# A change to a kernel

A Trainium2 kernel in raw Bass for eight cores. Each change is traced through the code before it is run; then its result is given, and at the end why.

## The inputs

From the reference program:

~~~python
kernel_name = 'mk_seq_preln_d1_jaxref_2048_5c7816'
def setup_inputs(seed: int = 0):
    np.random.seed(seed)
    _w = jnp.asarray
    def _L0_attn_setup():
        import jax, jax.numpy as jnp
        import numpy as np
        B, S, H = (2, 2048, 2048)
        NH, HD = (16, H // 16)
        WINDOW = 1024
        THETA = 10000.0
        EPS = 1e-06
        def rmsnorm(x, w):
            var = jnp.mean(jnp.square(x), axis=-1, keepdims=True)
            return x * jax.lax.rsqrt(var + EPS) * w
        def rope(x, cos, sin):
            d2 = x.shape[-1] // 2
            x1, x2 = (x[..., :d2], x[..., d2:])
            c = cos[None, :, None, :]
            s = sin[None, :, None, :]
            return jnp.concatenate([x1 * c - x2 * s, x2 * c + x1 * s], axis=-1)
        key = jax.random.key(seed)
        k1, k2, k3 = jax.random.split(key, 3)
        sc = 1.0 / np.sqrt(H)
        return {'hidden_states': jax.random.normal(k1, (B, S, H), dtype=jnp.float32), 'Wqkv': jax.random.normal(k2, (H, 3 * H), dtype=jnp.float32) * sc, 'q_norm_w': jnp.ones((H,), dtype=jnp.float32), 'k_norm_w': jnp.ones((H,), dtype=jnp.float32), 'Wo': jax.random.normal(k3, (H, H), dtype=jnp.float32) * sc}
    _L0_attn_in = _L0_attn_setup()
    def _L0_ffn_setup():
        import jax, jax.numpy as jnp
        import numpy as np
        def ternary_quantize(t, threshold, scale):
            return jnp.where(t > threshold, scale, jnp.where(t < -threshold, -scale, 0.0)).astype(t.dtype)
        key = jax.random.key(seed)
        k1, k2, k3 = jax.random.split(key, 3)
        B, S, D = (4, 4096, 2048)
        x = jax.random.normal(k1, (B, S, D), dtype=jnp.float32)
        weight = jax.random.normal(k2, (D, D), dtype=jnp.float32) * 0.02
        rram_variation = jax.random.normal(k3, (D, D), dtype=jnp.float32) * 0.05
        return {'x': x, 'weight': weight, 'rram_variation': rram_variation}
    _L0_ffn_in = _L0_ffn_setup()
    _d = {
        "L0_attn_hidden_states": _L0_attn_in["hidden_states"],
        "L0_attn_Wqkv": _L0_attn_in["Wqkv"],
        "L0_attn_q_norm_w": _L0_attn_in["q_norm_w"],
        "L0_attn_k_norm_w": _L0_attn_in["k_norm_w"],
        "L0_attn_Wo": _L0_attn_in["Wo"],
        "L0_ffn_weight": _L0_ffn_in["weight"],
        "L0_ffn_rram_variation": _L0_ffn_in["rram_variation"],
    }
    _x0 = _d["L0_attn_hidden_states"]
    _d["L0_attn_hidden_states"] = jax.random.normal(jax.random.fold_in(jax.random.key(seed), 1), (1, 8192, 2048), dtype=_x0.dtype)
    del _x0
    return _d
~~~

## The kernel

This version passes the check below. Parts that the changes do not touch are left out, as marked.

~~~python
import numpy as np
import ml_dtypes
import concourse.bass as bass
import concourse.mybir as mybir
from concourse.bass_utils import run_bass_kernel_spmd
F32 = mybir.dt.float32
BF16 = mybir.dt.bfloat16
AF = mybir.ActivationFunctionType
ALU = mybir.AluOpType
bfdt = ml_dtypes.bfloat16
NCORES = 8
S, D = 8192, 2048
NH = 16
NT = 16
NQ = 8
LN_EPS = 1e-5
RMS_EPS = 1e-6
THETA = 10000.0
NEG = -1e30
V0, Q0, K0, V1, V2, V3, END = 0, 16, 48, 112, 128, 144, 160
BLOCKS = ([(8, V0, Q0)] + [(c, Q0 + 8 * c, Q0 + 8 * (c + 1)) for c in range(4)]
          + [(4 + c, K0 + 16 * c, K0 + 16 * (c + 1)) for c in range(4)]
          + [(9, V1, V2), (10, V2, V3), (11, V3, END)])
HEADS = [12, 13, 14, 15, 0, 1, 2, 3, 4, 5, 6, 7, 8, 9, 10, 11]
POS = {h: p for p, h in enumerate(HEADS)}
VLAG = 1
NSTEP = NH * NQ
NFF = 64
NFF_B = 44
NFF_K = 52
LATE_LOAD_AT = {V1 + 18: 28, V1 + 20: 29, V1 + 23: 30, V1 + 25: 31}
LATE_STORE_AT = {V1 + 19: 13, V1 + 24: 14, V1 + 29: 15}
FF_LATE = {3: 52, 4: 53, 5: 54, 6: 55, 8: 56, 9: 57, 10: 58, 11: 59, 13: 60, 14: 61, 15: 62, 16: 63}
FF_AT = {}
ROPEQ_AT = {}
def plan():
    slots = []
    for c in range(4):
        slots += [Q0 + 8 * c + o for o in ((1, 3, 5, 7) if c % 2 == 0 else (2, 4, 6))]
    for p in range(NH):
        ROPEQ_AT[53 + 36 * p // 15] = p
    for g in range(53, 96):
        if g not in ROPEQ_AT:
            slots += [g] * (2 if g in (91, 93, 95) else 1)
    slots += [97, 98, 100, 102, 103, 105, 107, 108]
    assert len(slots) == NFF_K and sum(g < 96 for g in slots) == NFF_B
    for u, g in enumerate(slots):
        FF_AT.setdefault(g, []).append(u)
plan()
def build_nc():
    nc = bass.Bass("TRN2", target_bir_lowering=False)
    x_d = nc.dram_tensor("x_all", [NT * 128, D], F32, kind="ExternalInput").ap()
    wqkv_d = nc.dram_tensor("wqkv", [12, 128, 8192], F32, kind="ExternalInput").ap()
    wo_d = nc.dram_tensor("wo", [4, 128, 8192], F32, kind="ExternalInput").ap()
    wfT_d = nc.dram_tensor("wfT", [4, 128, 8192], F32, kind="ExternalInput").ap()
    rrT_d = nc.dram_tensor("rrT", [4, 128, 8192], F32, kind="ExternalInput").ap()
    qkw_d = nc.dram_tensor("qkw", [128, 2 * NH], F32, kind="ExternalInput").ap()
    cos_d = nc.dram_tensor("cosT", [128, 2048], F32, kind="ExternalInput").ap()
    sin_d = nc.dram_tensor("sinT", [128, 2048], F32, kind="ExternalInput").ap()
    role_d = nc.dram_tensor("role", [1, 1], mybir.dt.int32, kind="ExternalInput").ap()
    mask_d = nc.dram_tensor("mask", [128, 1280], BF16, kind="ExternalInput").ap()
    y_d = nc.dram_tensor("y", [NQ * 128, D], F32, kind="ExternalOutput").ap()
    vhbm = nc.dram_tensor("vhbm", [3, 128, 8192], BF16, kind="Internal").ap()
    qhbm = nc.dram_tensor("qhbm", [NH, 128, 1024], BF16, kind="Internal").ap()
    ffhbm = nc.dram_tensor("ffhbm", [4, 128, 8192], BF16, kind="Internal").ap()
    ident_dram = nc.inline_tensor(np.eye(128, dtype=bfdt), name="ident_c")
    ones_dram = nc.inline_tensor(np.ones((128, 128), dtype=bfdt), name="ones_c")
    bias_np = np.tile(np.array([LN_EPS, RMS_EPS, 128.0 * RMS_EPS], dtype=np.float32)[None, :], (128, 1))
    bias_dram = nc.inline_tensor(bias_np, name="bias_c")
    def sb(name, shape, dtype):
        return nc.alloc_sbuf_tensor(name, shape, dtype).ap()
    RA = sb("RA", [128, 32768], BF16)
    RB = sb("RB", [128, 32768], BF16)
    RC = sb("RC", [128, 16384], BF16)
    RW = sb("RW", [128, 16384], BF16)
    stg = sb("stg", [128, 4096], BF16)
    sq = sb("sq", [128, 1024], F32)
    tmp = sb("tmp", [128, 1024], BF16)
    ident = sb("ident", [128, 128], BF16)
    ones = sb("ones", [128, 128], BF16)
    qkw = sb("qkw_s", [128, 2 * NH], F32)
    bias = sb("bias", [128, 3], F32)
    bnst = sb("bnst", [128, 48], F32)
# ... lines 84 to 90 left out
    thr = sb("thr", [128, 4], F32)
    role = sb("role_s", [1, 1], mybir.dt.int32)
    ps = nc.alloc_psum_tensor("ps", [128, 4096], F32).ap()
    psb = ps.bitcast(BF16)
# ... lines 95 to 97 left out
    RA32, RB32, RC32, RW32 = (r.bitcast(F32) for r in (RA, RB, RC, RW))
    stg32 = stg.bitcast(F32)
    def xslot(t):
        return RB32[:, 2048 * (t % 4):2048 * (t % 4 + 1)]
    def xln(t):
        return RB[:, 16384 + 2048 * (t % 2):16384 + 2048 * (t % 2 + 1)]
    def xlnT(d, tok, n):
        return RA[:, 2048 * d + tok:2048 * d + tok + n]
    def rows(region, width, off, stride, n, m):
        return bass.AP(region.tensor, off, [[width, 128], [stride, n], [1, m]])
    def bank(b):
        return ps[:, 512 * b:512 * (b + 1)]
    def bankb(b, n):
        return psb[:, 1024 * b:1024 * b + n]
    def wslot(b):
        return RW[:, 8192 * (b % 2):8192 * (b % 2 + 1)]
    def kT(h, tok, n):
        return RB[:, 2048 * h + tok:2048 * h + tok + n]
    def qT(p, tok, n):
        return RC[:, 1024 * p + tok:1024 * p + tok + n]
    def vstg(n):
        return stg[:, 512 * (n % 4):512 * (n % 4 + 1)]
    QACC = [3, 4]
    KACC = [6, 7, 3, 4]
    ONESB = [5, 5, 5, 6, 7, 5]
    q_hl = [RB[:, 16384 + 512 * i:16384 + 512 * (i + 1)] for i in range(4)]
    q_root = [RB32[:, 8192 + 512 * i:8192 + 512 * (i + 1)] for i in range(2)]
    q_rawc, q_raws = RB32[:, 9216:10240], RB32[:, 10240:11264]
    q_cos, q_sin = RB[:, 22528:23552], RB[:, 23552:24576]
    k_hl = ([tmp[:, 512 * i:512 * (i + 1)] for i in range(2)] + [sq.bitcast(BF16)[:, 1024 + 512 * i:1536 + 512 * i] for i in range(2)]
            + [stg[:, 2048 + 512 * i:2048 + 512 * (i + 1)] for i in range(4)])
    k_rawc, k_raws = RC32[:, 4096:6144], RC32[:, 6144:8192]
    k_cos, k_sin = RC[:, 4096:6144], RC[:, 6144:8192]
    def sqs(n):
        return sq[:, 512 * (n % 2):512 * (n % 2 + 1)]
    def fw(k):
        if k < NFF_B // 2:
            return RB32[:, 12288 + 1024 * (k % 2):12288 + 1024 * (k % 2 + 1)]
        return RC32[:, 4096 + 1024 * (k % 2):4096 + 1024 * (k % 2 + 1)]
    def fr(k):
        if k < NFF_B // 2:
            return RB32[:, 14336 + 1024 * (k % 2):14336 + 1024 * (k % 2 + 1)]
        return RC32[:, 6144 + 1024 * (k % 2):6144 + 1024 * (k % 2 + 1)]
    def fo(u):
        if u >= NFF_K:
            return stg[:, 2048 + 512 * (u % 4):2048 + 512 * (u % 4 + 1)]
        return stg[:, 512 * (u % 8):512 * (u % 8 + 1)]
    mask_first, mask_last, mask_all = RW[:, 0:128], RW[:, 128:256], RW[:, 256:1280]
    def sm(n):
        c = 4672 + 1152 * (n % 2)
        return RW32[:, c:c + 1152]
    sqb = sq.bitcast(BF16)
    def prob(n):
        if n % 3 == 2:
            return sqb[:, 0:1152]
        return RW[:, 13952 + 1152 * (n % 3):13952 + 1152 * (n % 3 + 1)]
    def pT(n):
        return stg[:, 1152 * (n % 2):1152 * (n % 2 + 1)]
    VBASE = [0, 8192, 24576]
    def vtile(h, t):
        c, o = h // 4, 128 * (h % 4)
        if c == 3:
            return RC[:, 8192 + 512 * t + o:8192 + 512 * t + o + 128]
        return RA[:, VBASE[c] + 512 * t + o:VBASE[c] + 512 * t + o + 128]
    def scores(n):
        return ps[:, 0:1152] if n % 2 == 0 else ps[:, 1408:2560]
    WOB = [24576, 0, 8192, 16384]
    def x2(j, c0, n):
        return RA32[:, 2048 * j + c0:2048 * j + c0 + n]
    def xq(j):
        return stg[:, 2048 * (j % 2):2048 * (j % 2 + 1)]
    def ffw(c, d):
        if c < 2:
            return RW[:, 8192 * c + 512 * d:8192 * c + 512 * (d + 1)]
        return RB[:, 8192 * (c - 2) + 512 * d:8192 * (c - 2) + 512 * (d + 1)]
    def sem(name):
        return nc.alloc_semaphore(name)
    c_in = [sem(f"c_in{i}") for i in range(5)]
    x_in = [sem(f"x_in{i}") for i in range(4)]
    ln_bn, ln_aggr, ln_std, ln_rcp, ln_rs, ln_out = (sem(n) for n in ("ln_bn", "ln_aggr", "ln_std", "ln_rcp", "ln_rs", "ln_out"))
    xt6_pe, xt7_pe, xt6_out, xt7_out = (sem(n) for n in ("xt6_pe", "xt7_pe", "xt6_out", "xt7_out"))
    w_in = [[sem(f"w_in{s}{k}") for k in range(4)] for s in range(2)]
    pj_mm, pj_free = sem("pj_mm"), sem("pj_free")
    v0_spill = [sem(f"v0_spill{i}") for i in range(4)]
    v_spill = [sem(f"v_spill{i}") for i in range(4)]
    rms_acc, hl_out, ones_mm, rms_std, tab = (sem(n) for n in ("rms_acc", "hl_out", "ones_mm", "rms_std", "tab"))
    rms_rcp = sem("rms_rcp")
    qtab_in = [sem("qtab_in0"), sem("qtab_in1")]
    ktab_in = [sem(f"ktab_in{i}") for i in range(4)]
    q_rope, k_rope = sem("q_rope"), sem("k_rope")
    q_spill = [sem("q_spill0"), sem("q_spill1")]
    rope_t, rope_m = sem("rope_t"), sem("rope_m")
    fw_in = [sem(f"fw_in{i}") for i in range(2)]
    fr_in = [sem(f"fr_in{i}") for i in range(2)]
    ff_gt, ff_lt, ff_out = sem("ff_gt"), sem("ff_lt"), sem("ff_out")
    ff_spill = [sem(f"ff_spill{i}") for i in range(2)]
    mask_in = sem("mask_in")
    q_back = [sem(f"q_back{i}") for i in range(2)]
    v_back = [sem(f"v_back{i}") for i in range(3)]
    s_mm, s_max, p_exp, p_rcp, p_out = (sem(n) for n in ("s_mm", "s_max", "p_exp", "p_rcp", "p_out"))
    t5_pe, t6_pe, t5_out, t6_out, pv_mm, o_out = (sem(n) for n in ("t5_pe", "t6_pe", "t5_out", "t6_out", "pv_mm", "o_out"))
    wo_in = [sem(f"wo_in{i}") for i in range(4)]
    xr_in = [sem(f"xr_in{i}") for i in range(8)]
    ff_back = [sem(f"ff_back{i}") for i in range(4)]
    wo_mm, x2_out, l2_bn, l2_aggr, l2_std, l2_thr, l2_gt, xq_out = (
        sem(n) for n in ("wo_mm", "x2_out", "l2_bn", "l2_aggr", "l2_std", "l2_thr", "l2_gt", "xq_out"))
    xq5_pe, xq6_pe, xqT_out, ff_mm, y_res = (sem(n) for n in ("xq5_pe", "xq6_pe", "xqT_out", "ff_mm", "y_res"))
    y_out = [sem("y_out0"), sem("y_out1")]
    with nc.Block() as block:
        @block.sync
        def _(e):
            e.dma_start(out=bias[:], in_=bias_dram.ap()).then_inc(c_in[0], 16)
            e.dma_start(out=xslot(0), in_=x_d[0:128, :]).then_inc(x_in[0], 16)
            e.dma_start(out=ident[:], in_=ident_dram.ap()).then_inc(c_in[1], 16)
            e.dma_start(out=xslot(1), in_=x_d[128:256, :]).then_inc(x_in[1], 16)
            e.dma_start(out=ones[:], in_=ones_dram.ap()).then_inc(c_in[2], 16)
            e.dma_start(out=qkw[:], in_=qkw_d).then_inc(c_in[3], 16)
            e.dma_start(out=role[:], in_=role_d).then_inc(c_in[4], 16)
            e.wait_ge(w_in[0][2], 16)
            for t in range(2, NT):
                if t >= 4:
                    e.wait_ge(ln_out, t - 3)
                e.dma_start(out=xslot(t), in_=x_d[128 * t:128 * (t + 1), :]).then_inc(x_in[t % 4], 16)
            def ff_load(k):
                c, i = divmod(k, 8)
                if k >= 2:
                    e.wait_ge(ff_out, 2 * k - 2)
                e.dma_start(out=fw(k), in_=wfT_d[c][:, 1024 * i:1024 * (i + 1)]).then_inc(fw_in[k % 2], 16)
                e.dma_start(out=fr(k), in_=rrT_d[c][:, 1024 * i:1024 * (i + 1)]).then_inc(fr_in[k % 2], 16)
            def ff_store(q, half):
                e.wait_ge(ff_out, 4 * q + 4)
                e.dma_start(out=ffhbm[q // 4][:, 2048 * (q % 4):2048 * (q % 4 + 1)],
                            in_=stg[:, 2048 * half:2048 * (half + 1)]).then_inc(ff_spill[q % 2], 16)
            ff_load(0)
            ff_load(1)
            e.wait_ge(xt7_pe, NT)
            e.dma_start(out=q_rawc, in_=cos_d[:, 1024:2048]).then_inc(qtab_in[0], 16)
            e.dma_start(out=q_raws, in_=sin_d[:, 1024:2048]).then_inc(qtab_in[1], 16)
            for g in range(Q0, V1):
                for u in FF_AT.get(g, []):
                    if u % 2 and u // 2 + 2 < NFF_K // 2:
                        if u // 2 + 2 == NFF_B // 2:
                            e.wait_ge(q_spill[1], 16 * 8)
                        ff_load(u // 2 + 2)
                    if u % 4 == 3:
                        ff_store(u // 4, u // 4 % 2)
                if g in ROPEQ_AT:
                    p = ROPEQ_AT[g]
                    if p >= 4:
                        e.wait_ge(q_rope, p + 1)
                        e.dma_start(out=qhbm[p], in_=qT(p, 0, 1024)).then_inc(q_spill[p // 8], 16)
            e.wait_ge(ff_out, NFF_K)
            for g in range(V1, V3):
                c, t = 1 + (g - V1) // 16, g % 16
                e.wait_ge(pj_free, g + 1)
                e.dma_start(out=vhbm[c][:, 512 * t:512 * (t + 1)], in_=vstg(g)).then_inc(v_spill[g % 4], 16)
                if g < V1 + 4:
                    s = slice(512 * t, 512 * (t + 1))
                    e.dma_start(out=k_rawc[:, s], in_=cos_d[:, s]).then_inc(ktab_in[t], 16)
                    e.dma_start(out=k_raws[:, s], in_=sin_d[:, s]).then_inc(ktab_in[t], 16)
                if g == V1 + 15:
                    e.wait_ge(tab, 12)
                    ff_load(NFF_K // 2)
                    ff_load(NFF_K // 2 + 1)
                if g in LATE_LOAD_AT:
                    ff_load(LATE_LOAD_AT[g])
                if g in LATE_STORE_AT:
                    ff_store(LATE_STORE_AT[g], 1)
            e.wait_ge(pj_mm, V3)
            e.dma_start(out=RW[:, 0:1280], in_=mask_d).then_inc(mask_in, 16)
            e.wait_ge(k_rope, 32)
            e.dma_start(out=rows(RC, 16384, 4096, 1024, 4, 1024),
                        in_=bass.AP(qhbm.tensor, 4 * 131072, [[1024, 128], [131072, 4], [1, 1024]])).then_inc(q_back[0], 16)
            e.wait_ge(pj_mm, END)
            for i in range(4):
                e.wait_ge(v0_spill[i], 16 * 4)
                e.wait_ge(v_spill[i], 16 * 8)
            for c, n in ((0, 4), (1, 18)):
                e.wait_ge(pv_mm, n)
                e.dma_start(out=RA[:, VBASE[c]:VBASE[c] + 8192], in_=vhbm[c]).then_inc(v_back[c], 16)
            e.wait_ge(pv_mm, 32)
            e.dma_start(out=rows(RC, 16384, 8192, 1024, 8, 1024),
                        in_=bass.AP(qhbm.tensor, 8 * 131072, [[1024, 128], [131072, 8], [1, 1024]])).then_inc(q_back[1], 16)
            e.wait_ge(pv_mm, 48)
            e.dma_start(out=RA[:, VBASE[2]:VBASE[2] + 8192], in_=vhbm[2]).then_inc(v_back[2], 16)
            for j in (4, 5):
                e.dma_start(out=x2(j, 0, 2048), in_=x_d[1024 + 128 * j:1152 + 128 * j, :]).then_inc(xr_in[j], 16)
            for c, j0 in ((0, 0), (1, 2), (2, 6)):
                e.wait_ge(pv_mm, 64 + 32 * c)
                for j in (j0, j0 + 1):
                    e.dma_start(out=x2(j, 0, 2048), in_=x_d[1024 + 128 * j:1152 + 128 * j, :]).then_inc(xr_in[j], 16)
            for i in range(2):
                e.wait_ge(ff_spill[i], 16 * 8)
            e.dma_start(out=RW[:, 0:8192], in_=ffhbm[0]).then_inc(ff_back[0], 16)
            e.dma_start(out=RW[:, 8192:16384], in_=ffhbm[1]).then_inc(ff_back[1], 16)
            e.wait_ge(wo_mm, 32)
            e.dma_start(out=RB[:, 0:8192], in_=ffhbm[2]).then_inc(ff_back[2], 16)
            e.dma_start(out=RB[:, 8192:16384], in_=ffhbm[3]).then_inc(ff_back[3], 16)
            for n in range(32):
                c, j = divmod(n, NQ)
                e.wait_ge(y_res, n + 1)
                e.dma_start(out=y_d[128 * j:128 * (j + 1), 512 * c:512 * (c + 1)],
                            in_=sq[:, 512 * (n % 2):512 * (n % 2 + 1)]).then_inc(y_out[n % 2], 16)
            e.wait_ge(y_out[0], 16 * 16)
            e.wait_ge(y_out[1], 16 * 16)
        @block.gpsimd
        def _(e):
            def w_load(b):
                c, g0, g1 = BLOCKS[b]
                if b >= 2:
                    e.wait_ge(pj_mm, BLOCKS[b - 2][2] + (6 if b == 9 else 0))
                for k in range(4):
                    e.dma_start(out=wslot(b)[:, 2048 * k:2048 * (k + 1)],
                                in_=wqkv_d[c][:, 2048 * k:2048 * (k + 1)]).then_inc(w_in[b % 2][k], 16)
            w_load(0)
            for t in range(NT):
                if t == 10:
                    e.wait_ge(ln_out, 13)
                    w_load(1)
                e.wait_ge(pj_free, t + 1)
                e.dma_start(out=vhbm[0][:, 512 * t:512 * (t + 1)], in_=vstg(t)).then_inc(v0_spill[t % 4], 16)
            for b in range(2, 12):
                w_load(b)
            def wo_load(c, k):
                e.dma_start(out=RB[:, WOB[c] + 2048 * k:WOB[c] + 2048 * (k + 1)],
                            in_=wo_d[c][:, 2048 * k:2048 * (k + 1)]).then_inc(wo_in[c], 16)
            for n in range(NSTEP):
                e.wait_ge(p_rcp, n + 1)
                e.tensor_scalar(out=prob(n), in0=prob(n), scalar1=rinv[:, n % 2:n % 2 + 1], scalar2=1.0, op0=ALU.mult,
                                op1=ALU.mult).then_inc(p_out, 1)
                if n >= 36 and n % 32 in (4, 8, 12, 16):
                    c = n // 32 - 1
                    e.wait_ge(s_mm, 32 * (c + 1))
                    wo_load(c, n % 32 // 4 - 1)
                if n in (106, 114, 122):
                    k = (n - 106) // 8
                    e.wait_ge(s_mm, 8 * (13 + k))
                    wo_load(3, k)
            e.wait_ge(s_mm, NSTEP)
            wo_load(3, 3)
        @block.tensor
        def _(e):
            e.wait_ge(c_in[1], 16)
            def w_wait(b, k):
                e.wait_ge(w_in[b % 2][k], 16 * (b // 2 + 1))
            def bank_free(g):
                if g >= 3:
                    e.wait_ge(pj_free, g - 2)
            def v_group(b, g, t):
                bank_free(g)
                for d in range(16):
                    if t == 0 and d % 4 == 0:
                        w_wait(b, d // 4)
                    m = e.matmul(bank(g % 3), xlnT(d, 128 * t, 128), wslot(b)[:, 512 * d:512 * (d + 1)],
                                 start=(d == 0), stop=(d == 15))
                m.then_inc(pj_mm, 1)
            def qk_group(b, g, hh, tok, first):
                bank_free(g)
                for d in range(16):
                    if first and d % 4 == 0:
                        w_wait(b, d // 4)
                    m = e.matmul(bank(g % 3), wslot(b)[:, 512 * d + 128 * hh:512 * d + 128 * (hh + 1)],
                                 xlnT(d, tok, 512), start=(d == 0), stop=(d == 15))
                m.then_inc(pj_mm, 1)
            def sum_rows(n, hl):
                if n == 0:
                    e.wait_ge(c_in[2], 16)
                e.wait_ge(hl_out, 2 * (n + 1))
                if n in (1, 2):
                    e.wait_ge(rms_std, n)
                if n == 5:
                    e.wait_ge(rms_std, 3)
                e.matmul(bank(ONESB[n]), ones[:], hl[0], start=True, stop=False)
                e.matmul(bank(ONESB[n]), ones[:], hl[1], start=False, stop=True).then_inc(ones_mm, 1)
            e.wait_ge(c_in[4], 16)
            has_halo = e.value_load(role[0:1, 0:1])
            for t in range(NT + VLAG):
                if t < NT:
                    e.wait_ge(ln_out, t + 1)
                    for d in range(16):
                        if d == 0 and t >= 1:
                            e.wait_ge(xt6_out, t)
                        if d == 8 and t >= 1:
                            e.wait_ge(xt7_out, t)
                        m = e.transpose(psb[:, 6144 + 128 * d:6144 + 128 * (d + 1)], xln(t)[:, 128 * d:128 * (d + 1)], ident[:])
                        if d == 7:
                            m.then_inc(xt6_pe, 1)
                    m.then_inc(xt7_pe, 1)
                if t >= VLAG:
                    e.wait_ge(xt6_out, t - VLAG + 1)
                    e.wait_ge(xt7_out, t - VLAG + 1)
                    v_group(0, t - VLAG, t - VLAG)
            for c in range(4):
                for hh in range(4):
                    for g in range(2):
                        qk_group(1 + c, Q0 + 8 * c + 2 * hh + g, hh, 1024 + 512 * g, hh == 0 and g == 0)
            for c in range(4):
                for hh in range(4):
                    for g in range(4):
                        n = K0 + 16 * c + 4 * hh + g
                        qk_group(5 + c, n, hh, 512 * g, hh == 0 and g == 0)
                        if n == 49:
                            sum_rows(0, q_hl[0:2])
                        if n == 51:
                            sum_rows(1, q_hl[2:4])
            for c in range(3):
                for t in range(NT):
                    n = V1 + 16 * c + t
                    v_group(9 + c, n, t)
                    if n in (115, 117, 119, 121):
                        g = (n - 115) // 2
                        sum_rows(2 + g, k_hl[2 * g:2 * g + 2])
            def q_ap(n):
                p, j = divmod(n, NQ)
                return qT(p, 128 * j, 128)
            def s_part(n, base, k0, k1, halo):
                p, j = divmod(n, NQ)
                cut = min(max(NQ - j, k0), k1) if not halo else k0
                masked = [(0, mask_first)] if k0 == 0 and cut == 0 else []
# ... lines 417 to 427 left out
            def s_wide(n, halo):
                p, j = divmod(n, NQ)
                if j == 0:
                    e.wait_ge(k_rope, 2 * (p + 1))
                if n == 32:
                    e.wait_ge(q_back[0], 16)
                if n == 64:
                    e.wait_ge(q_back[1], 16)
                base, l0 = (0, 0) if n % 2 == 0 else (1408, 1)
                s_part(n, base, l0, l0 + 4, halo)
                s_part(n, base, l0 + 4, l0 + 8, halo)
            def s_last(n, halo):
                if n % 2 == 0:
                    s_part(n, 0, 8, 9, halo).then_inc(s_mm, 1)
                else:
                    s_part(n, 1408, 0, 1, halo).then_inc(s_mm, 1)
            e.wait_ge(mask_in, 16)
            e.wait_ge(pj_free, END)
            def wo_part(n, p0, p1):
                j, c = divmod(n, 4)
                for p in range(p0, p1):
                    h = HEADS[p]
                    m = e.matmul(bank(n % 4), qT(p, 128 * j, 128), RB[:, WOB[c] + 512 * h:WOB[c] + 512 * (h + 1)],
                                 start=(p == 0), stop=(p == NH - 1))
                if p1 == NH:
                    m.then_inc(wo_mm, 1)
# ... lines 454 to 501 left out
            def xq_T(j):
                e.wait_ge(xq_out, j + 1)
                if j >= 1:
                    e.wait_ge(xqT_out, 2 * j)
                for d in range(16):
                    m = e.transpose(psb[:, 5120 + 128 * d:5120 + 128 * (d + 1)], xq(j)[:, 128 * d:128 * (d + 1)], ident[:])
                    if d == 7:
                        m.then_inc(xq5_pe, 1)
                m.then_inc(xq6_pe, 1)
            for j in range(NQ):
# ... lines 512 to 515 left out
                for c in range(4):
# ... lines 517 to 519 left out
                    if n >= 4:
                        e.wait_ge(x2_out, n - 3)
                    wo_part(n, NH - 1 if n < 3 else 0, NH)
                    if j >= 1 and c == 2:
                        xq_T(j - 1)
            for c in range(4):
                for j in range(NQ):
# ... lines 527 to 531 left out
                    if n < 4:
                        e.wait_ge(x2_out, 29 + n)
                    else:
                        e.wait_ge(y_res, n - 3)
                    for d in range(16):
# ... lines 537 to 541 left out
        def _(e):
            e.wait_ge(c_in[0], 16)
            def v_evac(g):
                e.wait_ge(pj_mm, g + 1)
                if g < Q0 and g >= 4:
                    e.wait_ge(v0_spill[g % 4], 16 * (g // 4))
                if g == V1:
                    e.wait_ge(ff_spill[0], 16 * 7)
                if V1 + 4 <= g < V3:
                    e.wait_ge(v_spill[g % 4], 16 * ((g - V1) // 4))
                dst = vstg(g) if g < V3 else RC[:, 8192 + 512 * (g - V3):8192 + 512 * (g - V3 + 1)]
                e.copy(dst, bank(g % 3)).then_inc(pj_free, 1)
            for t in range(NT + VLAG + 1):
                if t < NT:
                    e.wait_ge(ln_aggr, t + 1)
                    e.activation(out=std[:, t % 2:t % 2 + 1], in_=mv[:, 2 * (t % 2) + 1:2 * (t % 2) + 2], func=AF.Sqrt,
                                 bias=LN_EPS).then_inc(ln_std, 1)
                if 1 <= t <= NT:
                    e.wait_ge(xt7_pe, t)
                    e.copy(rows(RA, 32768, 2048 * 8 + 128 * (t - 1), 2048, 8, 128),
                           bankb(7, 1024)).then_inc(xt7_out, 1)
                if t < NT:
                    e.wait_ge(ln_rs, t + 1)
                    if t >= 2:
                        e.wait_ge(xt7_pe, t - 1)
                    e.activation(out=xln(t), in_=xslot(t), func=AF.Identity, scale=rs[:, t % 2:t % 2 + 1],
                                 bias=nmr[:, t % 2:t % 2 + 1]).then_inc(ln_out, 1)
                if t >= VLAG + 1:
                    v_evac(t - VLAG - 1)
            def rms_root(n, dst, scale, b):
                e.wait_ge(ones_mm, n + 1)
                e.activation(out=dst, in_=bank(ONESB[n]), func=AF.Sqrt, scale=scale, bias=b).then_inc(rms_std, 1)
            e.wait_ge(c_in[3], 16)
            for g in range(Q0, V1):
                k = g - Q0
                if g < K0:
                    h, tg = k // 2, k % 2
                    dst, wcol = qT(POS[h], 512 * tg, 512), qkw[:, h:h + 1]
                else:
                    h, tg = (g - K0) // 4, (g - K0) % 4
                    dst, wcol = kT(h, 512 * tg, 512), qkw[:, NH + h:NH + h + 1]
                e.wait_ge(pj_mm, g + 1)
                if g == K0 + 32:
                    e.wait_ge(ones_mm, 2)
                if g == K0 + 36:
                    e.wait_ge(tab, 4)
                if g == K0 + 44:
                    e.wait_ge(q_rope, NH)
                if g == K0 + 48:
                    e.wait_ge(ff_out, NFF_B)
                e.activation(out=dst, in_=bank(g % 3), func=AF.Identity, scale=wcol)
                if k >= 2:
# ... lines 594 to 597 left out
                if g == 52:
                    rms_root(1, q_root[1], 1.0 / 16.0, 128.0 * RMS_EPS)
            for g in range(V1, END):
                if g == V3:
                    e.wait_ge(ff_out, NFF)
                v_evac(g)
                if g in (116, 118, 120, 122):
                    n = (g - 116) // 2
                    if n == 0:
                        e.wait_ge(rms_acc, 96)
                    if n >= 2:
                        e.wait_ge(tab, 4 + 2 * (n - 1))
                    rms_root(2 + n, sqs(n), 1.0 / 2048.0, RMS_EPS)
            for i in range(NSTEP + 4):
                n = i - 3
                if 0 <= n < NSTEP:
                    e.wait_ge(t6_pe, n + 1)
                    if n >= 2:
                        e.wait_ge(pv_mm, n - 1)
                    e.copy(pT(n)[:, 640:1152], bankb(6, 512)).then_inc(t6_out, 1)
                if i < NSTEP:
                    e.wait_ge(s_max, i + 1)
                    if i >= 3:
                        e.wait_ge(t6_pe, i - 2)
                    if i >= 4:
                        e.wait_ge(p_rcp, i - 3)
                    e.activation(out=prob(i), in_=sm(i), func=AF.Exp, scale=-1.0, bias=negm[:, i % 4:i % 4 + 1],
                                 accum_out=rowsum[:, i % 4:i % 4 + 1]).then_inc(p_exp, 1)
                if i >= 7 and i % 4 == 3:
                    qd = (i - 7) // 4
                    p = qd // 2
# ... lines 629 to 639 left out
        def _(e):
            for t in range(NT + 1):
                if t < NT:
                    e.wait_ge(x_in[t % 4], 16 * (t // 4 + 1))
                    b0 = 24 * (t % 2)
# ... lines 645 to 651 left out
                if t >= 1:
                    e.wait_ge(xt6_pe, t)
                    e.tensor_copy(out=rows(RA, 32768, 128 * (t - 1), 2048, 8, 128), in_=bankb(6, 1024)).then_inc(xt6_out, 1)
                if t < NT:
                    r, m = rs[:, t % 2:t % 2 + 1], mv[:, 2 * (t % 2):2 * (t % 2) + 1]
                    e.wait_ge(ln_std, t + 1)
                    if t >= 2:
                        e.wait_ge(ln_out, t - 1)
                    e.reciprocal(r, std[:, t % 2:t % 2 + 1]).then_inc(ln_rcp, 1)
                    e.wait_ge(ln_rcp, t + 1)
                    e.scalar_tensor_tensor(nmr[:, t % 2:t % 2 + 1], m, -1.0, r, ALU.mult, ALU.mult).then_inc(ln_rs, 1)
            def ff_unit(u):
                k, c = u // 2, slice(512 * (u % 2), 512 * (u % 2 + 1))
                e.wait_ge(fw_in[k % 2], 16 * (k // 2 + 1))
                if u >= 1:
                    e.wait_ge(ff_out, u)
                t = tmp if u < NFF_K else sq.bitcast(BF16)
                e.tensor_single_scalar(t[:, 0:512], fw(k)[:, c], 0.2, ALU.is_gt).then_inc(ff_gt, 1)
                e.wait_ge(ff_gt, u + 1)
                e.scalar_tensor_tensor(t[:, 512:1024], fw(k)[:, c], -0.2, t[:, 0:512], ALU.is_lt, ALU.subtract).then_inc(ff_lt, 1)
                e.wait_ge(fr_in[k % 2], 16 * (k // 2 + 1))
                e.wait_ge(ff_lt, u + 1)
                if u == 0:
                    for i in range(4):
                        e.wait_ge(v0_spill[i], 16 * 4)
                if u % 4 == 0 and u > NFF_K:
                    e.wait_ge(ff_spill[(u // 4 - 1) % 2], 16 * ((u // 4 - 1) // 2 + 1))
                elif u % 4 == 0 and u >= 8:
                    e.wait_ge(ff_spill[u // 4 % 2], 16 * (u // 8))
                e.scalar_tensor_tensor(fo(u), fr(k)[:, c], 1.0 / 0.6, t[:, 512:1024], ALU.mult, ALU.subtract).then_inc(ff_out, 1)
            def split(n, acc, hl):
                e.tensor_copy(out=hl[0], in_=bank(acc)).then_inc(hl_out, 1)
                e.wait_ge(hl_out, 2 * n + 1)
                e.tensor_sub(hl[1], bank(acc), hl[0]).then_inc(hl_out, 1)
            def tables(n, r, rawc, raws, cosr, sinr):
                e.wait_ge(rms_std, n + 1)
                e.reciprocal(r, r).then_inc(rms_rcp, 1)
                e.wait_ge(rms_rcp, n + 1)
                e.tensor_mul(cosr, rawc, r).then_inc(tab, 1)
                e.tensor_mul(sinr, raws, r).then_inc(tab, 1)
            def rope(k, z, cosr, sinr, done):
                e.tensor_mul(tmp[64:128, :], z[0:64, :], sinr[0:64, :]).then_inc(rope_t, 1)
                e.tensor_mul(tmp[0:64, :], z[64:128, :], sinr[64:128, :]).then_inc(rope_t, 1)
                e.wait_ge(rope_t, 2 * k + 2)
                e.tensor_mul(z, z, cosr).then_inc(rope_m, 1)
                e.wait_ge(rope_m, k + 1)
                e.tensor_add(z, z, tmp[:]).then_inc(done, 1)
            nrope = nff = 0
            for g in range(Q0, V1):
                k = g - Q0
                acc = bank(QACC[k % 2]) if g < K0 else bank(KACC[(g - K0) % 4])
                if g == K0:
                    e.wait_ge(rms_acc, 32)
# ... lines 705 to 708 left out
                if k < 2 or 0 <= g - K0 < 4:
                    e.tensor_copy(out=acc, in_=sqs(k)).then_inc(rms_acc, 1)
                else:
                    e.wait_ge(rms_acc, k - 1)
                    e.tensor_add(acc, acc, sqs(k)).then_inc(rms_acc, 1)
                if g in (50, 52):
                    n = (g - 50) // 2
                    e.wait_ge(qtab_in[0], 16)
                    e.wait_ge(qtab_in[1], 16)
                    c = slice(512 * n, 512 * (n + 1))
                    tables(n, q_root[n], q_rawc[:, c], q_raws[:, c], q_cos[:, c], q_sin[:, c])
                if g in ROPEQ_AT:
                    p = ROPEQ_AT[g]
                    if p == 0:
                        e.wait_ge(tab, 4)
                    else:
                        e.wait_ge(q_rope, p)
                    e.wait_ge(ff_out, nff)
                    rope(p, qT(p, 0, 1024), q_cos, q_sin, q_rope)
                    nrope = p + 1
                for u in FF_AT.get(g, []):
                    if nrope:
                        e.wait_ge(q_rope, nrope)
                    nff = u + 1
                    ff_unit(u)
            def k_table(n):
                c = slice(512 * n, 512 * (n + 1))
                e.wait_ge(ktab_in[n], 32)
                tables(2 + n, sqs(n), k_rawc[:, c], k_raws[:, c], k_cos[:, c], k_sin[:, c])
            e.wait_ge(rms_acc, 96)
            e.wait_ge(ff_out, NFF_K)
            split(2, KACC[0], k_hl[0:2])
            split(3, KACC[1], k_hl[2:4])
            e.wait_ge(ff_spill[1], 16 * 6)
            split(4, KACC[2], k_hl[4:6])
            split(5, KACC[3], k_hl[6:8])
            e.wait_ge(q_spill[0], 16 * 4)
            for n in range(4):
                k_table(n)
            e.wait_ge(tab, 12)
            for k in range(32):
                p, half = divmod(k, 2)
                z = kT(HEADS[p], 1024 * half, 1024)
                c = slice(1024 * half, 1024 * (half + 1))
                if k >= 1:
                    e.wait_ge(k_rope, k)
                else:
                    e.wait_ge(q_rope, NH)
                rope(16 + k, z, k_cos[:, c], k_sin[:, c], k_rope)
                if k in FF_LATE:
                    ff_unit(FF_LATE[k])
            for i in range(NSTEP + 3):
                if i < NSTEP:
# ... lines 762 to 805 left out
            for n in range(32):
                c, j = divmod(n, NQ)
                e.wait_ge(ff_mm, n + 1)
                if n >= 2:
                    e.wait_ge(y_out[n % 2], 16 * (n // 2))
                e.scalar_tensor_tensor(sq[:, 512 * (n % 2):512 * (n % 2 + 1)], bank(n % 4), -0.3, x2(j, 512 * c, 512),
                                       ALU.mult, ALU.add).then_inc(y_res, 1)
    return nc
_NC_CACHE = {}
def kernel(L0_attn_hidden_states, L0_attn_Wqkv, L0_attn_q_norm_w, L0_attn_k_norm_w,
           L0_attn_Wo, L0_ffn_weight, L0_ffn_rram_variation):
    X = np.ascontiguousarray(np.asarray(L0_attn_hidden_states, dtype=np.float32)
                             .reshape(S, D))
    def blocks(w):
        n = w.shape[1] // 512
        return np.ascontiguousarray(w.reshape(16, 128, n, 512).transpose(2, 1, 0, 3).reshape(n, 128, 8192))
# ... lines 822 to 826 left out
    kw = np.asarray(L0_attn_k_norm_w, dtype=np.float32)
    qkw = np.ascontiguousarray(np.concatenate([qw.reshape(NH, 128).T, kw.reshape(NH, 128).T], axis=1))
    inv_freq = 1.0 / THETA ** (np.arange(0, 64, dtype=np.float64) / 64.0)
    if "nc" not in _NC_CACHE:
# ... lines 831 to 843 left out
        fr = inv_freq[:, None] * pos[None, :]
# ... lines 845 to 862 left out
~~~

## The check

Each version is built for the chip and then run in the instruction-level simulator with its race detector on. The run must end, and the outputs must be finite and agree with the reference within bounds. A version can fail by a data race, a semaphore race, a deadlock, NaN or inf, wrong values, a read of memory that it has not written, or a refusal by the build. The simulator fills memory that was never written with NaN and refuses most reads of bytes that still belong to an earlier tile.

## Change 1, to the kernel above

~~~diff
--- before.py
+++ after.py
@@ -26,22 +26,20 @@
 VLAG = 1
 NSTEP = NH * NQ
 NFF = 64
-NFF_B = 44
-NFF_K = 52
-LATE_LOAD_AT = {V1 + 18: 28, V1 + 20: 29, V1 + 23: 30, V1 + 25: 31}
-LATE_STORE_AT = {V1 + 19: 13, V1 + 24: 14, V1 + 29: 15}
-FF_LATE = {3: 52, 4: 53, 5: 54, 6: 55, 8: 56, 9: 57, 10: 58, 11: 59, 13: 60, 14: 61, 15: 62, 16: 63}
+NFF_B = 48
+NFF_K = 56
+FF_LATE = {3: 56, 4: 57, 5: 58, 6: 59, 8: 60, 9: 61, 10: 62, 11: 63}
 FF_AT = {}
 ROPEQ_AT = {}
 def plan():
-    slots = []
-    for c in range(4):
-        slots += [Q0 + 8 * c + o for o in ((1, 3, 5, 7) if c % 2 == 0 else (2, 4, 6))]
+    slots = [Q0 + 5, Q0 + 7]
+    for c in range(1, 4):
+        slots += [Q0 + 8 * c + o for o in (1, 3, 5, 7)]
     for p in range(NH):
         ROPEQ_AT[53 + 36 * p // 15] = p
     for g in range(53, 96):
         if g not in ROPEQ_AT:
-            slots += [g] * (2 if g in (91, 93, 95) else 1)
+            slots += [g] * (2 if g in (64, 76, 83, 90, 92, 94, 95) else 1)
     slots += [97, 98, 100, 102, 103, 105, 107, 108]
     assert len(slots) == NFF_K and sum(g < 96 for g in slots) == NFF_B
     for u, g in enumerate(slots):
@@ -191,6 +189,7 @@
     fr_in = [sem(f"fr_in{i}") for i in range(2)]
     ff_gt, ff_lt, ff_out = sem("ff_gt"), sem("ff_lt"), sem("ff_out")
     ff_spill = [sem(f"ff_spill{i}") for i in range(2)]
+    fwl_in, frl_in, ffl_spill = ([sem(f"{n}{i}") for i in range(2)] for n in ("fwl_in", "frl_in", "ffl_spill"))
     mask_in = sem("mask_in")
     q_back = [sem(f"q_back{i}") for i in range(2)]
     v_back = [sem(f"v_back{i}") for i in range(3)]
@@ -207,14 +206,15 @@
         @block.sync
         def _(e):
             e.dma_start(out=bias[:], in_=bias_dram.ap()).then_inc(c_in[0], 16)
+            e.dma_start(out=role[:], in_=role_d).then_inc(c_in[4], 16)
             e.dma_start(out=xslot(0), in_=x_d[0:128, :]).then_inc(x_in[0], 16)
             e.dma_start(out=ident[:], in_=ident_dram.ap()).then_inc(c_in[1], 16)
             e.dma_start(out=xslot(1), in_=x_d[128:256, :]).then_inc(x_in[1], 16)
             e.dma_start(out=ones[:], in_=ones_dram.ap()).then_inc(c_in[2], 16)
-            e.dma_start(out=qkw[:], in_=qkw_d).then_inc(c_in[3], 16)
-            e.dma_start(out=role[:], in_=role_d).then_inc(c_in[4], 16)
             e.wait_ge(w_in[0][2], 16)
             for t in range(2, NT):
+                if t == 4:
+                    e.dma_start(out=qkw[:], in_=qkw_d).then_inc(c_in[3], 16)
                 if t >= 4:
                     e.wait_ge(ln_out, t - 3)
                 e.dma_start(out=xslot(t), in_=x_d[128 * t:128 * (t + 1), :]).then_inc(x_in[t % 4], 16)
@@ -224,23 +224,24 @@
                     e.wait_ge(ff_out, 2 * k - 2)
                 e.dma_start(out=fw(k), in_=wfT_d[c][:, 1024 * i:1024 * (i + 1)]).then_inc(fw_in[k % 2], 16)
                 e.dma_start(out=fr(k), in_=rrT_d[c][:, 1024 * i:1024 * (i + 1)]).then_inc(fr_in[k % 2], 16)
-            def ff_store(q, half):
-                e.wait_ge(ff_out, 4 * q + 4)
-                e.dma_start(out=ffhbm[q // 4][:, 2048 * (q % 4):2048 * (q % 4 + 1)],
-                            in_=stg[:, 2048 * half:2048 * (half + 1)]).then_inc(ff_spill[q % 2], 16)
+            e.wait_ge(pj_mm, Q0 + 2)
             ff_load(0)
+            e.wait_ge(pj_mm, Q0 + 4)
             ff_load(1)
-            e.wait_ge(xt7_pe, NT)
-            e.dma_start(out=q_rawc, in_=cos_d[:, 1024:2048]).then_inc(qtab_in[0], 16)
-            e.dma_start(out=q_raws, in_=sin_d[:, 1024:2048]).then_inc(qtab_in[1], 16)
             for g in range(Q0, V1):
+                if g == Q0 + 20:
+                    e.dma_start(out=q_rawc, in_=cos_d[:, 1024:2048]).then_inc(qtab_in[0], 16)
+                    e.dma_start(out=q_raws, in_=sin_d[:, 1024:2048]).then_inc(qtab_in[1], 16)
                 for u in FF_AT.get(g, []):
                     if u % 2 and u // 2 + 2 < NFF_K // 2:
                         if u // 2 + 2 == NFF_B // 2:
                             e.wait_ge(q_spill[1], 16 * 8)
                         ff_load(u // 2 + 2)
                     if u % 4 == 3:
-                        ff_store(u // 4, u // 4 % 2)
+                        q = u // 4
+                        e.wait_ge(ff_out, u + 1)
+                        e.dma_start(out=ffhbm[q // 4][:, 2048 * (q % 4):2048 * (q % 4 + 1)],
+                                    in_=stg[:, 2048 * (q % 2):2048 * (q % 2 + 1)]).then_inc(ff_spill[q % 2], 16)
                 if g in ROPEQ_AT:
                     p = ROPEQ_AT[g]
                     if p >= 4:
@@ -255,14 +256,6 @@
                     s = slice(512 * t, 512 * (t + 1))
                     e.dma_start(out=k_rawc[:, s], in_=cos_d[:, s]).then_inc(ktab_in[t], 16)
                     e.dma_start(out=k_raws[:, s], in_=sin_d[:, s]).then_inc(ktab_in[t], 16)
-                if g == V1 + 15:
-                    e.wait_ge(tab, 12)
-                    ff_load(NFF_K // 2)
-                    ff_load(NFF_K // 2 + 1)
-                if g in LATE_LOAD_AT:
-                    ff_load(LATE_LOAD_AT[g])
-                if g in LATE_STORE_AT:
-                    ff_store(LATE_STORE_AT[g], 1)
             e.wait_ge(pj_mm, V3)
             e.dma_start(out=RW[:, 0:1280], in_=mask_d).then_inc(mask_in, 16)
             e.wait_ge(k_rope, 32)
@@ -287,7 +280,8 @@
                 for j in (j0, j0 + 1):
                     e.dma_start(out=x2(j, 0, 2048), in_=x_d[1024 + 128 * j:1152 + 128 * j, :]).then_inc(xr_in[j], 16)
             for i in range(2):
-                e.wait_ge(ff_spill[i], 16 * 8)
+                e.wait_ge(ff_spill[i], 16 * 7)
+                e.wait_ge(ffl_spill[i], 16)
             e.dma_start(out=RW[:, 0:8192], in_=ffhbm[0]).then_inc(ff_back[0], 16)
             e.dma_start(out=RW[:, 8192:16384], in_=ffhbm[1]).then_inc(ff_back[1], 16)
             e.wait_ge(wo_mm, 32)
@@ -316,8 +310,25 @@
                     w_load(1)
                 e.wait_ge(pj_free, t + 1)
                 e.dma_start(out=vhbm[0][:, 512 * t:512 * (t + 1)], in_=vstg(t)).then_inc(v0_spill[t % 4], 16)
-            for b in range(2, 12):
+            def ffl_load(k):
+                c, i = divmod(k, 8)
+                e.dma_start(out=fw(k), in_=wfT_d[c][:, 1024 * i:1024 * (i + 1)]).then_inc(fwl_in[k % 2], 16)
+                e.dma_start(out=fr(k), in_=rrT_d[c][:, 1024 * i:1024 * (i + 1)]).then_inc(frl_in[k % 2], 16)
+            def ffl_store(q):
+                e.wait_ge(ff_out, 4 * q + 4)
+                e.dma_start(out=ffhbm[q // 4][:, 2048 * (q % 4):2048 * (q % 4 + 1)],
+                            in_=stg[:, 2048:4096]).then_inc(ffl_spill[q % 2], 16)
+            for b in range(2, 11):
                 w_load(b)
+            e.wait_ge(tab, 12)
+            ffl_load(28)
+            ffl_load(29)
+            w_load(11)
+            e.wait_ge(ff_out, 58)
+            ffl_load(30)
+            ffl_store(14)
+            ffl_load(31)
+            ffl_store(15)
             def wo_load(c, k):
                 e.dma_start(out=RB[:, WOB[c] + 2048 * k:WOB[c] + 2048 * (k + 1)],
                             in_=wo_d[c][:, 2048 * k:2048 * (k + 1)]).then_inc(wo_in[c], 16)
@@ -608,6 +619,7 @@
                     if n >= 2:
                         e.wait_ge(tab, 4 + 2 * (n - 1))
                     rms_root(2 + n, sqs(n), 1.0 / 2048.0, RMS_EPS)
+            e.wait_ge(ffl_spill[1], 16)
             for i in range(NSTEP + 4):
                 n = i - 3
                 if 0 <= n < NSTEP:
@@ -662,20 +674,29 @@
                     e.scalar_tensor_tensor(nmr[:, t % 2:t % 2 + 1], m, -1.0, r, ALU.mult, ALU.mult).then_inc(ln_rs, 1)
             def ff_unit(u):
                 k, c = u // 2, slice(512 * (u % 2), 512 * (u % 2 + 1))
-                e.wait_ge(fw_in[k % 2], 16 * (k // 2 + 1))
+                late = u >= NFF_K
+                t = sq.bitcast(BF16) if late else tmp
+                if late:
+                    e.wait_ge(fwl_in[k % 2], 16 * ((u - NFF_K) // 4 + 1))
+                else:
+                    e.wait_ge(fw_in[k % 2], 16 * (k // 2 + 1))
                 if u >= 1:
                     e.wait_ge(ff_out, u)
-                t = tmp if u < NFF_K else sq.bitcast(BF16)
                 e.tensor_single_scalar(t[:, 0:512], fw(k)[:, c], 0.2, ALU.is_gt).then_inc(ff_gt, 1)
                 e.wait_ge(ff_gt, u + 1)
                 e.scalar_tensor_tensor(t[:, 512:1024], fw(k)[:, c], -0.2, t[:, 0:512], ALU.is_lt, ALU.subtract).then_inc(ff_lt, 1)
-                e.wait_ge(fr_in[k % 2], 16 * (k // 2 + 1))
+                if late:
+                    e.wait_ge(frl_in[k % 2], 16 * ((u - NFF_K) // 4 + 1))
+                else:
+                    e.wait_ge(fr_in[k % 2], 16 * (k // 2 + 1))
                 e.wait_ge(ff_lt, u + 1)
                 if u == 0:
                     for i in range(4):
                         e.wait_ge(v0_spill[i], 16 * 4)
-                if u % 4 == 0 and u > NFF_K:
-                    e.wait_ge(ff_spill[(u // 4 - 1) % 2], 16 * ((u // 4 - 1) // 2 + 1))
+                if u == NFF_K:
+                    e.wait_ge(ff_spill[1], 16 * 7)
+                elif u == NFF_K + 4:
+                    e.wait_ge(ffl_spill[0], 16)
                 elif u % 4 == 0 and u >= 8:
                     e.wait_ge(ff_spill[u // 4 % 2], 16 * (u // 8))
                 e.scalar_tensor_tensor(fo(u), fr(k)[:, c], 1.0 / 0.6, t[:, 512:1024], ALU.mult, ALU.subtract).then_inc(ff_out, 1)
@@ -739,7 +760,7 @@
             e.wait_ge(ff_out, NFF_K)
             split(2, KACC[0], k_hl[0:2])
             split(3, KACC[1], k_hl[2:4])
-            e.wait_ge(ff_spill[1], 16 * 6)
+            e.wait_ge(ff_spill[1], 16 * 7)
             split(4, KACC[2], k_hl[4:6])
             split(5, KACC[3], k_hl[6:8])
             e.wait_ge(q_spill[0], 16 * 4)
~~~

### Trace

1. Hunks in order.
 - Constants: `NFF_B` 44→48, `NFF_K` 52→56. The late load and store tables go. `FF_LATE` keeps 8 units, 56..63. `plan()` gets new slots.
 - New semaphores `fwl_in`, `frl_in`, `ffl_spill`, two each.
 - SP: the `role` DMA moves first, and `qkw` moves to t == 4. `ff_load(0)` and `ff_load(1)` go behind `pj_mm` 18 and 20. The wait `xt7_pe` NT is removed, and the q tables load at g = 36. Late loads and stores leave SP. The final wait becomes `ff_spill` 7 each plus `ffl_spill`.
 - gpsimd: `ffl_load` and `ffl_store` go around `w_load(11)`.
 - ScalarE: a wait on `ffl_spill[1]` before attention.
 - VectorE: `ff_unit` chooses semaphores by `late`, and the wait before `split(4)` becomes 16*7.

2. Do the asserts in `plan()` hold? Slots below 48 number 2 + 12 = 14. `ROPEQ_AT` holds 53,55,57,60,62,65,67,69,72,74,77,79,81,84,86,89, which is 16 values. 43 − 16 = 27 remain in 53..95. The doubled 64,76,83,90,92,94,95 are all outside that set, so 27 + 7 = 34. 14 + 34 = 48 and 48 + 8 = 56. Both asserts hold.

3. Moved constants. PE waits `c_in[4]` for `role` and ScalarE waits `c_in[3]` for `qkw` after its LN loop. SP issues `qkw` at t == 4, before its `ln_out` wait. Neither reader can run ahead of its DMA.

4. Does SP waiting on `pj_mm` 18 and 20 close a cycle? VectorE first needs ff data at u = 0, g = 21. PE group 19 needs `pj_free` 17, the evacuation of g = 16. ScalarE reaches that with no ff unit in the way, so `pj_mm` 20 arrives. u = 1 is at g = 23 (k = 0), and u = 2 at g = 25 needs k = 1. `w_load(1)` depends on `ln_out` 13 only. No cycle.

5. `xt7_pe` NT was the guard for `q_rawc`, RB 18432..20480, which covers the odd `xln` slot. Is it lost? SP has now passed `wait_ge(pj_mm, Q0 + 4)`. Every transpose precedes group 16 in PE order, and the Trainium skill's TensorE page states that matmuls start and complete in program order; a transpose is a matmul in transpose mode. The guard is therefore stronger. The table DMAs are issued at g = 36, after u up to g = 35 only, while their reader `tables` runs at g = 50. `fw(0)` starts at RB 24576, past `q_sin`'s end.

6. Early stream, first trips. u = 1 triggers `ff_load(2)` behind `ff_out` 2, so slot 0 (units 0 and 1) is free. u = 3 stores q = 0 after `ff_out` 4. At u = 8, `ff_spill[0]` ≥ 16 covers q = 0.

7. Move from RB to RC. Units 38,39 are at g = 90, 40 at 91, 41,42 at 92, 43 at 93, 44,45 at 94, 46,47 at 95. u = 43 loads k = 23, the last in RB. u = 45 gives k = 24 = `NFF_B // 2`, so SP waits `q_spill[1]` 128. Those eight stores (p = 8..15) were issued by g = 89 < 94. `fw` and `fr` then use RC 8192..16384, exactly qT 8..15. ScalarE writes head 12 (RB 24576) at g = 96 behind `ff_out` 48, and units 0..47 are all at g ≤ 95. Unit 48 at g = 97 waits `fw_in[0]` 16*13, and even k 0..24 give 13 loads.

8. End of the early stream. u = 51 loads k = 27 (27 < 28). u = 55 at g = 108 stores q = 13. Each `ff_spill` gets seven stores: q 0,2..12 and q 1,3..13. `v_evac(V1)` waits `ff_spill[0]` 112, covering q = 12 in half 0. `split(4)` waits `ff_spill[1]` 112, covering q = 13 in stg 2048..4096 before `k_hl[4]` is written. The 7 there is required and present.

9. Scratch `tmp` now serves units 52..55 too. Splits 2 and 3 write `tmp` and sq only after `ff_out` NFF_K = 56, and rope waits `ff_out` nff. SP loads `k_rawc` over the RC ff slots after `ff_out` 56 as well.

10. Late loads 28 and 29 on gpsimd write RC 8192..16384, the bytes of `k_rawc`/`k_raws`. `wait_ge(tab, 12)` is 4 q + 8 k increments, so every read of the raw tables has ended. Could the wait hang? tab 12 needs `ones_mm` from n = 121, in block 9, whose weights were issued earlier; its table data comes from SP at g = 112..115. Block 10 is also already issued. It closes.

11. `w_load(11)` waits `pj_mm` 128. ScalarE stops only at g = V3 = 144 on `ff_out` 64, so groups up to 127 complete. Then `ff_out` 58 needs units 56 and 57 only, from load 28. Load 30 reuses slot 0 after both. `ffl_store(14)` waits 60, which needs load 29, already issued. Load 31 follows, with slot 1 free since units 58 and 59 are done. Store 15 waits 64. ScalarE gets its 64, and PE gets block 11.

12. VectorE late waits, by number. u = 56,57: `fwl_in[0]` 16; u = 58,59: `fwl_in[1]` 16; u = 60,61: `fwl_in[0]` 32; u = 62,63: `fwl_in[1]` 32. `frl_in` is the same. Can two DMAs fill one count? Load 30 is issued after `ff_out` 58, past the waits for 16 in units 56 and 57; load 31 after `ff_out` 60, past those of 58 and 59. No mixed increments.

13. Output staging. u = 56 writes stg 2048 after `ff_spill[1]` 112, and the `k_hl` readers ended before tab 12. u = 60 waits `ffl_spill[0]` 16; store 14 was issued before load 31, with no dependence on unit 60. Late scratch is sq[0:512]; its earlier root values were consumed by tab 12. ScalarE writes `prob(2)` there only after `ff_out` 64.

14. Store 15 now runs on gpsimd's queue and reads stg 2048..4096. `pT(1)` spans 1152..2304; ScalarE's part, 1792..2304, crosses into it. The new `e.wait_ge(ffl_spill[1], 16)` stands before that loop. The other part of `pT(1)`, 1152..1792, stays below 2048. `xq` comes much later, behind attention.

15. Who orders the `vstg` stores (stg 0..2048) with `pT`? The attention lines of VectorE and PE are partly left out. The removed SP late loads and stores waited on no `v_spill`, so no printed guard for this left with them.

16. Final reads of `ffhbm`: SP waits 7 stores on each `ff_spill` and 16 on each `ffl_spill`, in total q = 0..15. Chunks 14 and 15 are `ffhbm[3]` columns 4096..8192, written once each. Both late DMAs are F32 to F32 or BF16 to BF16, legal from gpsimd. The six added semaphores keep the total below the 256 on the core, of which some are reserved.

17. Weighing: counts, slots and queues all match the new 56/8 division. The riskiest new access is store 15 from gpsimd against ScalarE's `pT(1)` write, closed by `e.wait_ge(ffl_spill[1], 16)`; next is loads 28/29 over the raw k tables, closed by `e.wait_ge(tab, 12)`. No printed line leads to a fault, so the forecast is a pass, with residual doubt in the omitted attention lines.

Verdict before the run: it passes the check (chance of passing: 90 in 100).

### Result

The version passed the check. It also gave the right result on a Trainium2 chip.

## Why change 1 passed

A near version failed with a data race:

~~~text
RaceCondition: Single-core race (core 0)
WRITE(stg) without proper synchronization with prior op READ(stg) that updates ffl_spill1 to 16, but this WRITE only waited on ffl_spill1 >= 0. The prior op is SDMA packets on SWDGE queue 0 (qPoolDynamic) engines 0,1,2,3,4,5,6,7,8,9,10,11,12,13,14,15 (#73 on engine 0).
Prior Instruction I-505 :  PL DMACopy out=[dt.bfloat16@ffhbm_set+3151872:[[8192, 128], [1, 2048]]] in=[dt.bfloat16@stg_set+2048:[[4096, 128], [1, 2048]]] queue=qPoolDynamic mode=Copy oob_is_err=True cce_op=AluOpType.bypass single_packet=False ant_dge_precooked=False  update:S[ffl_spill1]+=16
[cut]
~~~

From that version to this one:

~~~diff
--- before.py
+++ after.py
@@ -620,4 +620,5 @@
                         e.wait_ge(tab, 4 + 2 * (n - 1))
                     rms_root(2 + n, sqs(n), 1.0 / 2048.0, RMS_EPS)
+            e.wait_ge(ffl_spill[1], 16)
             for i in range(NSTEP + 4):
                 n = i - 3
~~~

The easiest break is the move of the last late store from SP to the Pool queue. `ffl_store(15)` reads `stg[:, 2048:4096]`; ScalarE's copy into `pT(1)[:, 640:1152]` writes stg 1792..2304. `ff_out` 64 proves that VectorE finished unit 63, not that the DMA has read its bytes. The line that keeps it right is `e.wait_ge(ffl_spill[1], 16)` before ScalarE's attention loop.

The near version lacks only that line. Its message names a READ of `stg` from column 2048 by I-505, writing `ffhbm_set+3151872`, which is 3·1048576 + 6144, so q = 15. The later WRITE "only waited on ffl_spill1 >= 0". The message does not print the writer; likely it is the copy for n = 1.

In the earlier kernel the store sat on SP before the mask DMA. Both span 128 partitions, so both use 16 engines. The Trainium skill's DMA page says a semaphore write lands only after every earlier write from that SDMA engine. So `mask_in` at 16, awaited by PE, likely covered the store (inference, not run). The Pool queue has no such link.

The deciding rule is that an engine may overwrite a DMA's source only once it is ordered behind that DMA, as by its completion count or by a later DMA on the same queue whose semaphore also covered it. The message applies it, and the same page calls the completion semaphore the ordering an author has.

The trace in hindsight. The forecast was right. Step 14 decided it: store 15 on gpsimd against the upper part of `pT(1)`, closed by the new wait. Two asides are loose, and neither touches the verdict. Step 1 says that the `role` DMA moves first, but it is second, behind `bias`. Step 4 says that `w_load(1)` depends on `ln_out` 13 only, but gpsimd has also waited `pj_free` up to 10 by then; those groups use block 0 alone, so there is still no cycle. The slot counts (14 + 34 + 8 = 56), thirteen even loads for unit 48, seven stores per `ff_spill` and the late waits of 16 and 32 recount correctly. Step 14's lower part of `pT(1)` and step 15's `vstg` ordering rest on left-out attention lines. Step 15 missed that SP's stores precede the mask DMA, whose `mask_in` PE awaits; the pass settles its doubt for the checker.

To carry over. When a DMA store moves to another issuing queue, look for later DMAs on the old queue whose semaphore also covered it, and give each engine that next overwrites the store's source a wait on the store's own completion count.
